# A change to a kernel

A Trainium2 kernel in raw Bass. Each change is traced through the code before it is run; then its result is given, and at the end why.

## The inputs

The reference program's inputs, by name, type and shape:

~~~text
x: float32 [128, 64, 128]
ctx_1024: float32 [128, 64, 128]
itok_BxS_0_4095: int32 [128, 64]
itok_BxS_0_511: int32 [128, 64]
L0_xattn_Wq: float32 [128, 128]
L0_xattn_bq: float32 [128]
L0_xattn_Wk: float32 [128, 128]
L0_xattn_bk: float32 [128]
L0_xattn_Wv: float32 [128, 128]
L0_xattn_bv: float32 [128]
L0_xattn_Wo: float32 [128, 128]
L0_xattn_bo: float32 [128]
L0_ffn_w1: float32 [512, 128]
L0_ffn_b1: float32 [512]
L0_ffn_w2: float32 [128, 512]
L0_ffn_b2: float32 [128]
L1_xattn_Wq: float32 [128, 128]
L1_xattn_bq: float32 [128]
L1_xattn_Wk: float32 [128, 128]
L1_xattn_bk: float32 [128]
L1_xattn_Wv: float32 [128, 128]
L1_xattn_bv: float32 [128]
L1_xattn_Wo: float32 [128, 128]
L1_xattn_bo: float32 [128]
L1_ffn_sim_matrix: float32 [128, 16]
L1_ffn_gates: float32 [16]
L1_ffn_q_proj: float32 [16, 128, 128]
L1_ffn_k_proj: float32 [16, 128, 128]
L1_ffn_v_proj: float32 [16, 128, 128]
L1_ffn_o_proj: float32 [16, 128, 128]
L2_xattn_Wq: float32 [128, 128]
L2_xattn_Wkv: float32 [16, 128]
L2_xattn_Wc: float32 [128, 128]
L2_ffn_attn_nw: float32 [128]
L2_ffn_attn_nb: float32 [128]
L2_ffn_wg: float32 [128, 8]
L2_ffn_inter_w: float32 [8, 128, 512]
L2_ffn_inter_b: float32 [8, 512]
L2_ffn_output_w: float32 [8, 512, 128]
L2_ffn_output_b: float32 [8, 128]
L2_ffn_res_inter_w: float32 [128, 512]
L2_ffn_res_inter_b: float32 [512]
L2_ffn_res_output_w: float32 [512, 128]
L2_ffn_res_output_b: float32 [128]
L2_ffn_res_coef: float32 [128, 2]
L3_xattn_kv_pos_ids: int32 [64]
L3_xattn_Wq: float32 [128, 128]
L3_xattn_Wkv: float32 [128, 256]
L3_xattn_Wo: float32 [128, 128]
L3_ffn_W_in: float32 [128, 512]
L3_ffn_b_in: float32 [512]
L3_ffn_W_out: float32 [512, 128]
L3_ffn_b_out: float32 [128]
~~~

## The kernel

This version passes the check below. Parts that the changes do not touch are left out, as marked.

~~~python
from contextlib import ExitStack
from collections import namedtuple
import concourse.bass as bass
import numpy as np
from concourse import mybir
ALU = mybir.AluOpType
ACT = mybir.ActivationFunctionType
AX_X = mybir.AxisListType.X
F32 = mybir.dt.float32
BF16 = mybir.dt.bfloat16
I32 = mybir.dt.int32
P = 128
D = 128
S = 64
H = 16
HD = D // H
TG = 4
GT = TG * P
SG = GT // S
# ... lines 20 to 39 left out
    def wait(self, n=None):
        n = self.n if n is None else n
        self.eng.wait_ge(self.sem, n if self.i is None else self.per * self.i + n)
    def close(self):
        assert self.i is None or self.per == self.n, f"a round has {self.n} steps, not {self.per}"
def wait(eng, sem, value):
    if not isinstance(value, int) or value > 0:
        eng.wait_ge(sem, value)
def settle(eng, k):
    eng.sem_inc(k.settled, 1)
def pipeline(eng, count, parts, unroll=2, behind=2):
# ... lines 51 to 89 left out
        last = dve.tensor_scalar(h[:, j, :], k.x[:, t, :], k.mv[:, t, 0:1], k.rstd[:, bass.ds(t, 1)],
                                 ALU.subtract, ALU.mult)
# ... lines 92 to 103 left out
        last = dve.bn_aggr(k.mvn[:, u, j, :], k.bn6[:, u, j, :])
# ... lines 105 to 129 left out
        last = dve.bn_aggr(k.mvn[:, par, j, :], k.bn6[:, par, j, :])
# ... lines 131 to 149 left out
        last = pe.transpose(out[:, P * j:P * j + P], src[:, j, :], k.ident[:, :])
# ... lines 151 to 187 left out
def phase_l0_attention(nc, k):
    d = k.dram
    with ExitStack() as ctx:
        def sb(name, shape, dt=F32):
            return ctx.enter_context(nc.sbuf_tensor(f"l0a_{name}", shape, dt))
# ... lines 193 to 220 left out
        def _(sp):
# ... lines 222 to 225 left out
            def load(g, m):
                wait(sp, s.v_psum, g - 1)
# ... lines 228 to 231 left out
        def _(pe):
# ... lines 233 to 237 left out
            def turn(g, m):
                pe.wait_ge(s.h_ready, g + 1)
                wait(pe, s.oT_ready, g - 1)
                four_transposes(pe, k, turn_bank, h).then_inc(s.hT_psum, 1)
# ... lines 242 to 249 left out
            def project(g, m):
                pe.wait_ge(s.oT_ready, g + 1)
                wait(pe, s.xn_ready, g)
                bias_rows(y_bank, 2)
                for j in range(TG):
                    last = pe.matmul(y_bank[:, D * j:D * j + D], oT[:, P * j:P * j + P], w[:, 3, :], start=False, stop=True,
                                     skip_group_check=True)
                last.then_inc(s.y_psum, 1)
            def keys(g, m):
# ... lines 259 to 264 left out
                last.then_inc(s.k_psum, 1)
            def queries(g, m):
# ... lines 267 to 272 left out
                last.then_inc(s.q_psum, 1)
            def weigh(g, m):
                pe.wait_ge(s.kq_ready, g + 1)
                pe.wait_ge(s.vT_ready, g + 1)
                wait(pe, s.o_ready, g)
                for q in range(SG):
                    lo = S * (q % 2)
                    last = pe.matmul(o_bank[lo:lo + S, D * (q // 2):D * (q // 2) + D], vT[:, S * q:S * q + S], kq[:, q, :],
                                     start=True, stop=True)
                last.then_inc(s.o_psum, 1)
            def values(g, m):
                wait(pe, s.vT_ready, g)
                pe.matmul(v_bank, w[:, 2, :], ctxT[:, m, :], start=True, stop=True).then_inc(s.v_psum, 1)
# ... lines 286 to 291 left out
        def _(act):
# ... lines 293 to 303 left out
            def copy_hT(g, m):
                act.wait_ge(s.hT_psum, g + 1)
                wait(act, s.q_psum, g)
                act.copy(hT[:, :], turn_bank).then_inc(s.hT_ready, 1)
            def features_k(g, m):
                act.wait_ge(s.k_psum, g + 1)
# ... lines 310 to 312 left out
            def features_q(g, m):
                act.wait_ge(s.q_psum, g + 1)
                act.activation(e[:, 0, :], q_bank, ACT.Exp)
                act.activation(r[:, 0, :], q_bank, ACT.Relu).then_inc(s.q_ready, 1)
            def copy_vT(g, m):
                act.wait_ge(s.v_psum, g + 1)
                wait(act, s.o_psum, g)
# ... lines 320 to 326 left out
        def _(pool):
            def copy_mv(g, m):
                pool.wait_ge(s.stats_ready, g + 1)
                settle(pool, k)
                pool.tensor_copy(k.mv[:, bass.ds(TG * g, TG), :], k.mvn[:, 0]).then_inc(s.mv_copied, 1)
            pipeline(pool, k.NG, [(3, copy_mv)])
        @block.vector
        def _(dve):
# ... lines 335 to 350 left out
            def mask(g, m):
                dve.wait_ge(s.kq_psum, g + 1)
                wait(dve, s.o_psum, g)
# ... lines 354 to 357 left out
            def new_x(g, m):
# ... lines 359 to 372 left out
            def divide(g, m):
                dve.wait_ge(s.o_psum, g + 1)
                dve.wait_ge(s.den_ready, g + 1)
                wait(dve, s.oT_psum, g)
                dve.tensor_tensor(o[:, :, :].rearrange("p t (h e) -> p (t h) e", e=HD), o_bank.rearrange("p (h e) -> p h e", e=HD),
                                  den[:, :].unsqueeze(2).to_broadcast([P, TG * H, HD]), ALU.mult).then_inc(s.o_ready, 1)
# ... lines 379 to 410 left out
def phase_l0_ffn(nc, k):
    d = k.dram
    FC = F0 // P
    with ExitStack() as ctx:
        def sb(name, shape, dt=F32):
            return ctx.enter_context(nc.sbuf_tensor(f"l0f_{name}", shape, dt))
# ... lines 417 to 435 left out
        half = sb("half", [P, TG])
# ... lines 437 to 442 left out
        def _(sp):
# ... lines 444 to 446 left out
            slots = EXPERTS * k.cap
# ... lines 448 to 513 left out
        def _(pool):
            pool.memset(zero[:, :], 0.0).then_inc(s.zeroed, 1)
            pool.wait_ge(s.weights, 16 * 4)
            pool.memset(half[:, :], -0.5).then_inc(s.half_ready, 1)
            pool.wait_ge(s.half_ready, 1)
            def rms2(g, par):
# ... lines 520 to 524 left out
                pool.tensor_tensor(scal[:, par, 4, :], scal[:, par, 3, :], half[:, :], ALU.pow).then_inc(s.rms2_ready, 1)
# ... lines 526 to 528 left out
        def _(dve):
# ... lines 530 to 578 left out
            def new_x(g, par):
                dve.wait_ge(s.y_psum, g + 1)
                def scaled(xn):
                    for j in range(TG):
                        last = dve.scalar_tensor_tensor(out=xn[:, j, :], in0=ps[7][:, D * j:D * j + D], scalar=scal[:, par, INV, j:j + 1],
                                                        in1=k.xb[:, par, j, :], op0=ALU.mult, op1=ALU.add)
                    last.then_inc(s.xn_ready, 1)
                x_update_dve(dve, k, s, g, par, scaled)
            pipeline(dve, k.NG, [(0, quantise_x), (1, bias), (2, quantise_h), (3, new_x)])
def attention_core(nc, k, name, r, softmax_scale, wo_name, mask=None, bo=None):
    assert k.NT % TG == 0
    with ExitStack() as ctx:
        def sb(n, shape, dt=F32):
            return ctx.enter_context(nc.sbuf_tensor(f"{name}_{n}", shape, dt))
        s = sems(nc, ctx, name, "biased xn_ready stats_chain stats_ready mv_copied weights cleared q_ready v_ready score_psum max_ready "
# ... lines 594 to 598 left out
        vbd = sb("vbd", [P, 2, 2, H // 2, 32])
# ... lines 600 to 614 left out
        def _(pool):
            pool.wait_ge(s.weights, 16 * 2)
            pool.memset(vbd[:, :, :, :, :].rearrange("p a b c d -> p (a b c d)"), 0.0).then_inc(s.cleared, 1)
# ... lines 618 to 628 left out
            def prepare_v(t, j):
                par = j % 2
                wait(pool, s.o_psum, t - 1)
                wait(pool, s.q_ready, upto(t + 3, k.NT))
                for p in range(2):
# ... lines 634 to 637 left out
                    ).then_inc(s.v_ready, 1)
                    pool.wait_ge(s.v_ready, 2 * t + 1 + p)
            def add_bias(t, j):
                if bo and j == TG - 1:
                    settle(pool, k)
                    x = k.x[:, bass.ds(t - TG + 1, TG), :]
                    pool.tensor_tensor(x, x, orow[:, :].unsqueeze(1).to_broadcast([P, TG, D]), ALU.add).then_inc(s.biased, TG)
            def copy_mv(t, j):
                if j == TG - 1:
                    pool.wait_ge(s.stats_ready, t + 1)
                    settle(pool, k)
                    pool.tensor_copy(k.mv[:, bass.ds(t - TG + 1, TG), :], k.mvn[:, 0]).then_inc(s.mv_copied, TG)
            pipeline(pool, k.NT, [(5, copy_mv), (2, add_bias), (0, prepare), (2, prepare_v)], unroll=TG)
        @block.tensor
        def _(pe):
            pe.wait_ge(s.weights, 16 * 2)
            def score(t, j):
# ... lines 655 to 669 left out
            def turn(t, j):
                par = j % 2
                pe.wait_ge(s.exp_ready, t + 1)
                wait(pe, s.pT_ready, t)
                for n in range(8):
                    last = pe.transpose(ps[4 + n // 4][:, P * (n % 4):P * (n % 4) + P],
                                        prob[:, par, 2 * n:2 * n + 2, :], k.ident[:, :])
                last.then_inc(s.pT_psum, 1)
            def weigh(t, j):
                par = j % 2
                pe.wait_ge(s.pT_ready, t + 1)
                pe.wait_ge(s.v_ready, 2 * t + 2)
# ... lines 682 to 692 left out
                last.then_inc(s.o_psum, 1)
            def project(t, j):
                pe.wait_ge(s.o_ready, t + 1)
                if j == 0:
                    wait(pe, s.xn_ready, t)
                pe.matmul(y_psum[:, j, :], oT[:, j % 2], wo[:, :], start=True, stop=True).then_inc(s.y_psum, 1)
            pipeline(pe, k.NT, [(1, score), (2, turn), (4, project), (3, weigh)], unroll=TG)
        @block.scalar
        def _(act):
            def copy_pT(t, j):
                act.wait_ge(s.pT_psum, t + 1)
                wait(act, s.o_psum, t - 1)
                act.copy(pT[:, j % 2].rearrange("p a n -> p (a n)"), k.banks[:, 4:6, :].rearrange("p a n -> p (a n)")).then_inc(s.pT_ready, 1)
            def exp(t, j):
                act.wait_ge(s.centred, t + 1)
                all_heads = prob[:, j % 2].rearrange("p a n -> p (a n)")
                act.activation(all_heads, all_heads, ACT.Exp, scale=softmax_scale).then_inc(s.exp_ready, 1)
            pipeline(act, k.NT, [(2, copy_pT), (1, exp)], unroll=TG)
        @block.vector
        def _(dve):
            dve.wait_ge(s.weights, 16 * 2)
            def centre(t, j):
                par = j % 2
                dve.wait_ge(s.score_psum, t + 1)
                dve.tensor_reduce(top[:, :].rearrange("p (a b) -> p a b", a=4), scores, AX_X, ALU.max).then_inc(s.max_ready, 1)
                dve.wait_ge(s.max_ready, t + 1)
                wait(dve, s.pT_psum, t - 1)
                dve.tensor_tensor(prob[:, par].rearrange("p (a b) n -> p a b n", a=4), scores,
                                  top[:, :].rearrange("p (a b) -> p a b", a=4).unsqueeze(3).to_broadcast([P, 4, 4, S]),
                                  ALU.subtract).then_inc(s.centred, 1)
            def normalise(t, j):
                par = j % 2
                dve.wait_ge(s.o_psum, t + 1)
                dve.reciprocal(rec[:, :], sum_psum).then_inc(s.rec_ready, 1)
                dve.wait_ge(s.rec_ready, t + 1)
                wait(dve, s.y_psum, t - 1)
                dve.tensor_tensor(oT[:, par], oT_psum, rec[:, :], ALU.mult).then_inc(s.o_ready, 1)
            def new_x(t, j):
# ... lines 731 to 756 left out
def store_v2(dve, k, r, g):
    for p in range(2):
        half = slice(64 * p, 64 * p + 64)
        out = r.v2[half, bass.ds(SG * g, SG), :].rearrange("k q (j n) -> k q j n", n=HD)
        psum = k.banks[half, 6:8, :].rearrange("k b (q j n) -> k (b q) j n", j=HD, n=2 * HD)[:, :, :, HD * p:HD * p + HD]
        last = dve.tensor_scalar(out, psum, 0.0, None, ALU.add)
# ... lines 763 to 765 left out
RING = 2 * TG
class AttentionCore:
    def __init__(self, nc, k, ctx, s, name, softmax_scale, bias=None, v_pairs=H // 2):
        def sb(n, shape, dt=F32):
            return ctx.enter_context(nc.sbuf_tensor(f"{name}_{n}", shape, dt))
# ... lines 771 to 774 left out
        self.vbd = sb("vbd", [P, 2, SG, v_pairs, 32])
# ... lines 776 to 786 left out
    def clear_v(self, pool, done):
        pool.memset(self.vbd[:, :, :, :, :].rearrange("p a b c d -> p (a b c d)"), 0.0).then_inc(done, 1)
    def score(self, pe, t, r, mask=None):
# ... lines 790 to 807 left out
    def turn(self, pe, t, r):
        s = self.s
        pe.wait_ge(s.exp_ready, t + 1)
        wait(pe, s.pT_ready, t)
        for n in range(8):
            last = pe.transpose(self.pT_banks[n // 4][:, P * (n % 4):P * (n % 4) + P],
                                self.prob[:, r % 2, 2 * n:2 * n + 2, :], self.k.ident[:, :])
        last.then_inc(s.pT_psum, 1)
    def weigh(self, pe, t, r):
        s, j, u = self.s, r % TG, r // TG
        pe.wait_ge(s.pT_ready, t + 1)
        pe.wait_ge(s.v_ready, t - j + TG)
# ... lines 820 to 830 left out
        last.then_inc(s.o_psum, 1)
    def project(self, pe, t, r):
        s, j = self.s, r % TG
        pe.wait_ge(s.o_ready, t + 1)
        if j == 0:
            wait(pe, s.xn_ready, t)
        pe.matmul(self.y_psum[:, j, :], self.oT[:, r % 2], self.wo[:, :], start=True, stop=True).then_inc(s.y_psum, 1)
    def exp(self, act, t, r):
        s = self.s
        act.wait_ge(s.centred, t + 1)
        all_heads = self.prob[:, r % 2].rearrange("p a n -> p (a n)")
        act.activation(all_heads, all_heads, ACT.Exp, scale=self.scale).then_inc(s.exp_ready, 1)
    def copy_pT(self, act, t, r):
        s = self.s
        act.wait_ge(s.pT_psum, t + 1)
        wait(act, s.o_psum, t - 1)
        act.copy(self.pT[:, r % 2].rearrange("p a n -> p (a n)"), self.k.banks[:, 2:4, :].rearrange("p a n -> p (a n)"))\
            .then_inc(s.pT_ready, 1)
    def centre(self, dve, t, r):
        s = self.s
        dve.wait_ge(s.score_psum, t + 1)
        dve.tensor_reduce(self.top[:, :], self.scores, AX_X, ALU.max).then_inc(s.max_ready, 1)
        dve.wait_ge(s.max_ready, t + 1)
        wait(dve, s.pT_psum, t - 1)
        dve.tensor_tensor(self.prob[:, r % 2], self.scores, self.top[:, :].unsqueeze(2).to_broadcast([P, H, S]),
                          ALU.subtract).then_inc(s.centred, 1)
    def normalise(self, dve, t, r):
        s = self.s
        dve.wait_ge(s.o_psum, t + 1)
        dve.reciprocal(self.rec[:, :], self.sum_psum).then_inc(s.rec_ready, 1)
        dve.wait_ge(s.rec_ready, t + 1)
        wait(dve, s.y_psum, t - 1)
        dve.tensor_tensor(self.oT[:, r % 2], self.oT_psum, self.rec[:, :], ALU.mult).then_inc(s.o_ready, 1)
    def new_x(self, dve, t, r):
# ... lines 865 to 884 left out
    def add_bias(self, pool, t, r):
        k, s = self.k, self.s
        if self.bias is not None and r % TG == TG - 1:
# ... lines 888 to 890 left out
            pool.tensor_tensor(x, x, self.bias.unsqueeze(1).to_broadcast([P, TG, D]), ALU.add).then_inc(s.biased, TG)
    def copy_mv(self, pool, t, r):
        k, s = self.k, self.s
        if r % TG == TG - 1:
            pool.wait_ge(s.stats_ready, t + 1)
            settle(pool, k)
            pool.tensor_copy(k.mv[:, bass.ds(t - TG + 1, TG), :], k.mvn[:, 0]).then_inc(s.mv_copied, TG)
    def v_slots(self, u, p):
        half = slice(64 * p, 64 * p + 64)
        return self.vbd[half, u].rearrange("k q (a e) (f n) -> k (q a) (e f) n", e=2, f=2)[:, :, 0:4:3, HD * p:HD * p + HD]
def phase_l1_attention(nc, k):
    with ExitStack() as ctx:
        def sb(name, shape, dt=F32):
            return ctx.enter_context(nc.sbuf_tensor(f"l1a_{name}", shape, dt))
        s = sems(nc, ctx, "l1a", CORE_SEMS + "var_ready std_ready rstd_ready bk_ready cleared ctx_loaded hT_psum hT_ready q_psum k_psum v_psum row_psum row_ready")
        orow = sb("orow", [P, D])
        core = AttentionCore(nc, k, ctx, s, "l1a", float(HD) ** -0.5, orow[:, :])
# ... lines 908 to 918 left out
        def _(sp):
# ... lines 920 to 925 left out
            def load(g, u):
                wait(sp, s.v_psum, TG * (g - 1))
# ... lines 928 to 931 left out
        def _(pool):
            core.clear_v(pool, s.cleared)
            pool.wait_ge(s.row_ready, 1)
            pipeline(pool, k.NT, [(8, lambda t, r: core.copy_mv(pool, t, r)), (1, lambda t, r: core.add_bias(pool, t, r))],
                     unroll=RING, behind=8)
        @block.tensor
        def _(pe):
            pe.wait_ge(s.weights, WEIGHTS)
            pe.matmul(hq_bank[:, 0:D], bv[:, 0:1].to_broadcast([P, P]), core.wo[:, :], start=True, stop=True).then_inc(s.row_psum, 1)
            pe.wait_ge(s.row_ready, 1)
            pe.wait_ge(s.cleared, 1)
            def feed(t, r):
                j, u = r % TG, r // TG
                at = t - j
                if j == 0:
                    pe.wait_ge(s.ctx_loaded, 4 * at + 16)
                    wait(pe, s.k_ready, at)
                    pe.matmul(k_bank, w[:, 1, :], ctxT[:, u, :], start=True, stop=True).then_inc(s.k_psum, TG)
                elif j == 1:
                    pe.wait_ge(s.x_read, at + TG)
                    wait(pe, s.v_ready, at)
                    four_transposes(pe, k, hq_bank, h).then_inc(s.hT_psum, TG)
                elif j == 2:
                    pe.wait_ge(s.hT_ready, at + TG)
                    pe.matmul(hq_bank, w[:, 0, :], hT[:, :], start=True, stop=True).then_inc(s.q_psum, TG)
                else:
# ... lines 958 to 962 left out
                    last.then_inc(s.v_psum, TG)
            pipeline(pe, k.NT, [(4, lambda t, r: core.score(pe, t, r, k.causalb[:, 0:S])), (5, lambda t, r: core.turn(pe, t, r)),
                                (7, lambda t, r: core.project(pe, t, r)), (6, lambda t, r: core.weigh(pe, t, r)), (0, feed)],
                     unroll=RING, behind=8)
        @block.scalar
        def _(act):
            finish_stats_act(act, k, s)
            act.wait_ge(s.bk_ready, 1)
            def spread_k(t, r, slots):
                j, u = r % TG, r // TG
                at = t - j
                act.wait_ge(s.k_psum, at + TG)
# ... lines 975 to 978 left out
            def feed(t, r):
# ... lines 980 to 983 left out
                elif j == 1:
                    act.wait_ge(s.hT_psum, at + TG)
                    wait(act, s.q_psum, at)
                    act.copy(hT[:, :], hq_bank).then_inc(s.hT_ready, TG)
                    spread_k(t, r, range(3, 6))
                elif j == 2:
                    spread_k(t, r, range(6, 8)).then_inc(s.k_ready, TG)
                    act.wait_ge(s.q_psum, at + TG)
                    act.activation(core.qT[:, u, :], hq_bank, ACT.Identity, bias=bqk[:, 0:1]).then_inc(s.q_ready, TG)
                else:
                    act.wait_ge(s.v_psum, at + TG)
                    wait(act, s.o_psum, at - TG)
                    for p in range(2):
                        half = slice(64 * p, 64 * p + 64)
                        last = act.copy(core.v_slots(u, p), hq_bank[half, :].rearrange("k (m e n) -> k m e n", e=2, n=HD))
                    last.then_inc(s.v_ready, TG)
            pipeline(act, k.NT, [(5, lambda t, r: core.copy_pT(act, t, r)), (4, lambda t, r: core.exp(act, t, r)), (0, feed)],
                     unroll=RING, behind=8)
# ... lines 1002 to 1019 left out
def first_max(dve, chain, z, count, w):
    shape = [P, z.shape[1], z.shape[2]]
    chain.wait(chain.did(dve.tensor_reduce(w.top, z, AX_X, ALU.max)))
    chain.wait(chain.did(dve.tensor_tensor(w.hot, z, w.top.unsqueeze(2).to_broadcast(shape), ALU.is_equal)))
    chain.wait(chain.did(dve.tensor_tensor(w.hot, w.hot, count.unsqueeze(1).to_broadcast(shape), ALU.mult)))
    chain.wait(chain.did(dve.tensor_reduce(w.index, w.hot, AX_X, ALU.min)))
    chain.wait(chain.did(dve.tensor_tensor(w.hot, count.unsqueeze(1).to_broadcast(shape),
                                           w.index.unsqueeze(2).to_broadcast(shape), ALU.is_equal)))
def weave(eng, count, deepest, step, unroll=2, behind=2):
# ... lines 1029 to 1040 left out
def phase_l1_ffn(nc, k):
# ... lines 1042 to 1045 left out
    with ExitStack() as ctx:
        def sb(name, shape, dt=F32):
            return ctx.enter_context(nc.sbuf_tensor(f"l1f_{name}", shape, dt))
        s = sems(nc, ctx, "l1f", X_SEMS + "weights w_chain sim_sums sim_root sigmoid norm_var norm_std h_ready hT_psum hT_ready "
                 "logit_psum g_chain gate_exp shift_ready rw_ready rwT_psum rwT_ready rw_stored "
                 "rwb0 rwb1 rwb2 rwb3 rwb4 rwb5 rwb6 rwb7 xe_ready qkv_psum q_copied v_copied "
# ... lines 1052 to 1080 left out
        def _(sp):
# ... lines 1082 to 1085 left out
            def spread(g, m):
# ... lines 1087 to 1090 left out
                for c in range(CHUNKS):
                    wait(sp, s.ae_ready, E * (g - 2) + EC * (c + 1))
                    sp.dma_start(rwb[:, m, EC * c:EC * c + EC, :],
                                 shares[bass.ds(g * E + EC * c, EC), :].unsqueeze(0).to_broadcast([P, EC, GT]))\
                        .then_inc(rwb_loaded[c], 16)
            pipeline(sp, k.NG, [(0, spread)], behind=4)
# ... lines 1097 to 1101 left out
        def _(pe):
# ... lines 1103 to 1106 left out
            def turn(g):
                pe.wait_ge(s.h_ready, g + 1)
                wait(pe, s.rw_ready, g)
                four_transposes(pe, k, h_bank, h).then_inc(s.hT_psum, 1)
# ... lines 1111 to 1119 left out
            def qkv(g, e):
                pe.wait_ge(s.xe_ready, E * g + e + 1)
                if e == 0:
                    wait(pe, s.q_copied, g)
                    wait(pe, s.v_copied, g)
# ... lines 1125 to 1130 left out
            def score(g):
                pe.wait_ge(s.q_copied, g + 1)
                wait(pe, s.ao_ready, g)
                pe.matmul(att_bank, k.identb[:, :], k.causal2b[:, :], start=True, stop=False, skip_group_check=True)
                for j in range(TG):
                    last = pe.matmul(att_bank[:, P * j:P * j + P], qT[:, P * j:P * j + P], kT[:, P * j:P * j + P],
                                     start=False, stop=True, skip_group_check=True)
                last.then_inc(s.score_psum, 1)
# ... lines 1139 to 1141 left out
            def weigh(g):
                pe.wait_ge(s.pT_ready, g + 1)
                pe.wait_ge(s.v_copied, g + 1)
                for j in range(TG):
                    last = pe.matmul(att_bank[:, P * j:P * j + P], v[:, j, :], pT[:, j, :], start=True, stop=True)
                last.then_inc(s.ao_psum, 1)
# ... lines 1148 to 1156 left out
            def step(n, m, live):
                for e in range(E):
                    if e == 1 and live(3):
                        turn_y(n - 3)
                    if e == 2 and live(0):
                        turn(n)
                    if e == 3 and live(2):
                        score(n - 2)
# ... lines 1165 to 1168 left out
                    if e == 11 and live(2):
                        weigh(n - 2)
# ... lines 1171 to 1179 left out
        def _(act):
# ... lines 1181 to 1198 left out
            def copy_qkv(g):
# ... lines 1200 to 1202 left out
                act.copy(kT[:, :], k_bank).then_inc(s.q_copied, 1)
                wait(act, s.ao_psum, g)
                act.copy(v[:, :, :].rearrange("p t c -> p (t c)"), v_bank).then_inc(s.v_copied, 1)
            def exp(g):
                act.wait_ge(s.c_ready, g + 1)
                act.activation(prob[:, :, :], prob[:, :, :], ACT.Exp, scale=float(D) ** -0.5).then_inc(s.exp_ready, 1)
            def copy_pT(g):
                act.wait_ge(s.pT_psum, g + 1)
                act.copy(pT[:, :, :].rearrange("p t n -> p (t n)"), att_bank).then_inc(s.pT_ready, 1)
# ... lines 1212 to 1219 left out
            def step(n, m, live):
                if live(0):
                    copy_hT(n, m(0))
                if live(2):
                    exp(n - 2)
                if live(0):
                    gate_exp(n)
                if live(2):
                    copy_pT(n - 2)
# ... lines 1229 to 1237 left out
        def _(dve):
            first_top, first_index, second_top, second_index, inactive, rec = (g1[:, n, :] for n in range(6))
            shifted, first_hot, second_hot, rest, active = (gw[:, n] for n in range(5))
            wide = lambda ap: ap.unsqueeze(2).to_broadcast([P, TG, E])
            every = lambda ap: ap.unsqueeze(1).to_broadcast([P, TG, E])
# ... lines 1243 to 1303 left out
            def centre(g):
                dve.wait_ge(s.score_psum, g + 1)
                sc = att_bank.rearrange("p (t n) -> p t n", n=P)
                dve.tensor_reduce(c1[:, 0, :], sc, AX_X, ALU.max).then_inc(s.c_chain, 1)
                dve.wait_ge(s.c_chain, 3 * g + 1)
                wait(dve, s.pT_psum, g)
                dve.tensor_tensor(prob[:, :, :], sc, c1[:, 0, :].unsqueeze(2).to_broadcast([P, TG, P]), ALU.subtract)\
                    .then_inc(s.c_ready, 1)
            def normalise(g):
                dve.wait_ge(s.exp_ready, g + 1)
                dve.tensor_reduce(c1[:, 1, :], prob[:, :, :], AX_X, ALU.add).then_inc(s.c_chain, 1)
                dve.wait_ge(s.c_chain, 3 * g + 2)
                dve.reciprocal(c1[:, 2, :], c1[:, 1, :]).then_inc(s.c_chain, 1)
                dve.wait_ge(s.c_chain, 3 * g + 3)
                dve.tensor_tensor(prob[:, :, :], prob[:, :, :], c1[:, 2, :].unsqueeze(2).to_broadcast([P, TG, P]), ALU.mult)\
                    .then_inc(s.p_ready, 1)
            def new_x(g, m):
                dve.wait_ge(s.yt_psum, g + 1)
                def add(xn):
                    dve.tensor_tensor(xn, k.xb[:, m], y_bank.rearrange("p (t c) -> p t c", c=D), ALU.add).then_inc(s.xn_ready, 1)
                x_update_dve(dve, k, s, g, m, add)
            def step(n, m, live):
                chain = Chain(dve, s.g_chain, n, 24)
                for e in range(E):
# ... lines 1328 to 1331 left out
                    if e == 5 and live(3):
                        new_x(n - 3, m(3))
                    if e == 7 and live(2):
                        centre(n - 2)
                    if e == 9 and live(2):
                        normalise(n - 2)
                    if 8 <= e <= 13 and live(0):
                        gate(n, chain, e - 8)
                if live(2):
                    for e in range(E):
                        weigh_ao(n - 2, m(2), e)
            weave(dve, k.NG, 3, step)
def phase_l2_attention(nc, k):
    with ExitStack() as ctx:
# ... lines 1346 to 1352 stand in the diff
        ctxT = sb("ctxT", [P, 2, GT])
        shift = sb("shift", [P, k.NT])
        h = sb("h", [P, TG, D])
        hT = sb("hT", [P, GT])
# ... lines 1357 to 1362 stand in the diff
        hot = sb("hot", [P, TG, P])
        hotT = sb("hotT", [P, GT])
        q_bank, c_bank = k.psum[6], k.psum[7]
        choice = c_bank[:, 0:TG * S].rearrange("p (t n) -> p t n", n=S)
        kvw = c_bank[:, TG * S:TG * S + TG * 2 * HD].rearrange("p (t n) -> p t n", n=2 * HD)
        WEIGHTS = 16 * 3
        block = ctx.enter_context(nc.Block())
        def at_group(part):
            return lambda t, r: part(t, r // TG) if r % TG == 0 else None
        @block.sync
        def _(sp):
            for dst, name in ((wq, "L2_xattn_WqT"), (wkv, "L2_xattn_WkvT"), (core.wo, "L2_xattn_WcT")):
                sp.dma_start(dst[:, :], k.dram[name]).then_inc(s.weights, 16)
            def load(g, u):
                wait(sp, s.kvw_ready, TG * (g - 1))
                wait(sp, s.ctx_loaded, 16 * g)
                sp.dma_start(ctxT[:, u, :], k.dram["ctxT"][:, bass.ds(g * GT, GT)]).then_inc(s.ctx_loaded, 16)
            pipeline(sp, k.NG, [(0, load)])
        @block.gpsimd
        def _(pool):
            pool.memset(hot[:, :, :].rearrange("p t n -> p (t n)"), 0.0).then_inc(s.cleared, 1)
            core.clear_v(pool, s.cleared)
            def keep_q(at, u):
# ... lines 1386 to 1392 stand in the diff
            pe.wait_ge(s.cleared, 2)
            def turn(at, u):
                pe.wait_ge(s.h_ready, at + TG)
                wait(pe, s.k_ready, at - TG)
                four_transposes(pe, k, q_bank, h).then_inc(s.hT_psum, TG)
            def queries(at, u):
                pe.wait_ge(s.hT_ready, at + TG)
                pe.matmul(q_bank, wq[:, :], hT[:, :], start=True, stop=True).then_inc(s.q_psum, TG)
# ... lines 1401 to 1407 stand in the diff
                    for b in range(2):
                        seq = slice(P * j + S * b, P * j + S * b + S)
                        last = pe.matmul(choice[S * b:S * b + S, j, :], q[:, u, seq], ctxT[:, u, seq], start=True, stop=True)
                last.then_inc(s.choice_psum, TG)
            def turn_hot(at, u):
                pe.wait_ge(s.hot_ready, at + TG)
                pe.wait_ge(s.kvw_ready, at + TG)
                four_transposes(pe, k, c_bank, hot).then_inc(s.hotT_psum, TG)
            def values(at, u):
                pe.wait_ge(s.hotT_ready, at + TG)
                for b in range(SG):
                    for p in range(2):
                        last = pe.matmul(c_bank[64 * p:64 * p + 64, HD * b:HD * b + HD], hotT[:, S * b:S * b + S], vw[:, b // 2, :],
                                         start=True, stop=True)
                last.then_inc(s.v_psum, TG)
            def keys(at, u):
                pe.wait_ge(s.hotT_ready, at + TG)
                pe.wait_ge(s.q_copied, upto(at + 2 * TG, k.NT))
                for j in range(TG):
# ... lines 1427 to 1434 stand in the diff
        def _(act):
            finish_stats_act(act, k, s)
            act.wait_ge(s.shift_ready, 1)
            def norm(at, u):
                wait(act, s.hT_psum, at)
                settle(act, k)
                for n in range(TG):
                    last = act.activation(h[:, n, :], k.x[:, bass.ds(at + n, 1), :], ACT.Identity, bias=shift[:, bass.ds(at + n, 1)],
                                          scale=k.rstd[:, bass.ds(at + n, 1)])
                last.then_inc(s.h_ready, TG)
            def copy_hT(at, u):
                act.wait_ge(s.hT_psum, at + TG)
                wait(act, s.q_psum, at)
                act.copy(hT[:, :], q_bank).then_inc(s.hT_ready, TG)
            def copy_q(at, u):
                act.wait_ge(s.q_psum, at + TG)
                wait(act, s.q_ready, at - TG)
                wait(act, s.choice_psum, at - TG)
                act.copy(q[:, u, :], q_bank).then_inc(s.q_copied, TG)
            def copy_kvw(at, u):
                act.wait_ge(s.choice_psum, at + TG)
                wait(act, s.k_psum, at)
                act.copy(vw[:, :, :], kvw[:, :, HD:2 * HD])
                act.copy(kw[:, :, :, :], kvw[:, :, 0:HD].unsqueeze(2).to_broadcast([P, TG, H, HD])).then_inc(s.kvw_ready, TG)
            def copy_hotT(at, u):
                act.wait_ge(s.hotT_psum, at + TG)
                wait(act, s.k_psum, at)
                act.copy(hotT[:, :], c_bank).then_inc(s.hotT_ready, TG)
            def spread_k(at, u, slots):
                act.wait_ge(s.k_psum, at + TG)
                wait(act, s.score_psum, at - TG)
# ... lines 1466 to 1472 stand in the diff
                                 (0, at_group(norm))], unroll=RING, behind=8)
        @block.vector
        def _(dve):
            finish_stats_dve(dve, k, s)
            dve.scalar_tensor_tensor(out=shift[:, :], in0=k.mv[:, :, 0], scalar=-1.0, in1=k.rstd[:, :], op0=ALU.mult, op1=ALU.mult)\
                .then_inc(s.shift_ready, 1)
            dve.wait_ge(s.cleared, 2)
            def choose(at, u):
                go = lambda ins: ins.then_inc(s.hot_chain, 1)
                wide = lambda ap: ap.unsqueeze(2).to_broadcast([P, TG, S])
                count = k.count128[:, S:P].unsqueeze(1).to_broadcast([P, TG, S])
                dve.wait_ge(s.kvw_ready, at + TG)
                go(dve.tensor_reduce(top[:, :], choice, AX_X, ALU.max))
                dve.wait_ge(s.hot_chain, at + 1)
                go(dve.tensor_tensor(marks[:, :, :], choice, wide(top[:, :]), ALU.is_equal))
                dve.wait_ge(s.hot_chain, at + 2)
                go(dve.tensor_tensor(marks[:, :, :], marks[:, :, :], count, ALU.mult))
                dve.wait_ge(s.hot_chain, at + 3)
                go(dve.tensor_reduce(index[:, :], marks[:, :, :], AX_X, ALU.min))
                dve.wait_ge(s.hot_chain, at + 4)
                wait(dve, s.hotT_psum, at)
                for b in range(2):
                    rows = slice(S * b, S * b + S)
                    last = dve.tensor_tensor(hot[rows, :, rows], count[rows], wide(index[:, :])[rows], ALU.is_equal)
# ... lines 1497 to 1511 stand in the diff
TWO_PI_HIGH = 6.28125
TWO_PI_LOW = 2 * np.pi - 6.28125
def l3_projections(nc, k, r):
    NP = k.NT + 1
    with ExitStack() as ctx:
        def sb(name, shape, dt=F32):
            return ctx.enter_context(nc.sbuf_tensor(f"l3p_{name}", shape, dt))
        s = sems(nc, ctx, "l3p", "var_ready std_ready rstd_ready weights t_chain angles_ready trig_ready table_ready ctx_loaded "
                 "h_ready hT_psum hT_ready q_psum q_chain q_roped qT_psum q_stored k_psum k_chain k_roped kT_psum k_stored v_psum v_stored")
# ... lines 1521 to 1528 left out
        table = sb("table", [P, 2, NP, HD])
        ctxT = sb("ctxT", [P, 2, GT])
        ctx2 = sb("ctx2", [P, 2, SG, 2, S])
# ... lines 1532 to 1539 left out
        def _(sp):
            for dst, name in ((wq, "L3_xattn_Wq2"), (wk, "L3_xattn_Wk2"), (wv, "L3_xattn_Wv"), (posi, "positions"), (segi, "segments")):
                sp.dma_start(dst[:, :], k.dram[name]).then_inc(s.weights, 16)
            def load(g, m):
                wait(sp, s.v_psum, g - 1)
# ... lines 1545 to 1551 left out
        def _(pe):
            pe.wait_ge(s.weights, 16 * 5)
            def turn(g, m):
                pe.wait_ge(s.h_ready, g + 1)
                wait(pe, s.hT_ready, g)
                wait(pe, s.q_stored, g - 2)
                four_transposes(pe, k, ps[0], h).then_inc(s.hT_psum, 1)
# ... lines 1559 to 1563 left out
            def project(g, m):
                pe.wait_ge(s.ctx_loaded, 48 * (g + 1))
                wait(pe, s.k_roped, g)
                both(4, ctxT[:, m], wk).then_inc(s.k_psum, 1)
                pe.wait_ge(s.hT_ready, g + 1)
                wait(pe, s.q_roped, g)
                both(2, hT[:, m], wq).then_inc(s.q_psum, 1)
                wait(pe, s.v_stored, g)
                for q in range(SG):
                    last = pe.matmul(ps[6 + q // 4][:, D * (q % 4):D * (q % 4) + D], ctx2[:, m, q], wv[:, :], start=True, stop=True)
                last.then_inc(s.v_psum, 1)
# ... lines 1575 to 1583 left out
            pipeline(pe, k.NG, [(0, turn), (2, turn_k), (2, turn_q), (1, project)])
        @block.scalar
        def _(act):
# ... lines 1587 to 1590 left out
            def copy_hT(g, m):
                act.wait_ge(s.hT_psum, g + 1)
                wait(act, s.q_psum, g - 1)
# ... lines 1594 to 1604 left out
        def _(dve):
# ... lines 1606 to 1614 left out
            go(dve.tensor_tensor(sin, pos[:, :].unsqueeze(2).to_broadcast([P, NP, HALF]), k.frequency.unsqueeze(1).to_broadcast([P, NP, HALF]), ALU.mult))
# ... lines 1616 to 1625 left out
            for half in range(2):
                dims = slice(HALF * half, HALF * half + HALF)
                chain.did(dve.tensor_copy(table[:, 0, :, dims], cos))
                chain.did(dve.tensor_scalar(table[:, 1, :, dims], sin, 2.0 * half - 1.0, None, ALU.mult))
# ... lines 1630 to 1633 left out
            def rope(out, bank, cos, sin, chain, done):
                for b in range(2):
                    tiles = slice(2 * b, 2 * b + 2)
                    src = ps[bank + b].rearrange("p (t a h e) -> p t a h e", t=2, a=2, e=HD)
                    for a, (trig, dst) in enumerate(((cos, out), (sin, part))):
                        for t in range(2):
                            chain.did(dve.tensor_tensor(dst[:, 2 * b + t].rearrange("p (h e) -> p h e", e=HD), src[:, t, a],
# ... lines 1641 to 1643 left out
            def rope_k(g, m):
                dve.wait_ge(s.k_psum, g + 1)
# ... lines 1646 to 1648 left out
                rope(kr, 4, *(lambda j, a=a: table[:, a, k.NT, :].unsqueeze(1).to_broadcast([P, H, HD]) for a in range(2)),
                     chain, s.k_roped)
                chain.close()
            def rope_q(g, m):
                dve.wait_ge(s.q_psum, g + 1)
# ... lines 1654 to 1656 left out
                rope(qr, 2, *(lambda j, a=a: table[:, a, bass.ds(TG * g + j, 1), :].to_broadcast([P, H, HD]) for a in range(2)),
                     chain, s.q_roped)
                chain.close()
            def store_v(g, m):
                dve.wait_ge(s.v_psum, g + 1)
                store_v2(dve, k, r, g).then_inc(s.v_stored, 1)
            pipeline(dve, k.NG, [(0, norm), (1, rope_k), (1, rope_q), (1, store_v)])
def l3_masks(nc, k, r, masks):
    with ExitStack() as ctx:
# ... lines 1666 to 1670 left out
        def _(dve):
            chain = Chain(dve, s.chain)
            chain.wait(chain.did(dve.tensor_tensor(away[:, :, :], k.count64.unsqueeze(1).to_broadcast([P, k.NT, S]),
                                                   r.segments[:, :].unsqueeze(2).to_broadcast([P, k.NT, S]), ALU.subtract)))
# ... lines 1675 to 1677 left out
def phase_l3_attention(nc, k):
    with ExitStack() as ctx:
# ... lines 1680 to 1689 left out
        def rhs(pe, t, par):
            pe.wait_ge(ready, t + 1)
            return mask_b[:, par].unsqueeze(1).to_broadcast([P, 4, S])
        attention_core(nc, k, "l3a", r, float(HD) ** -0.5, "L3_xattn_Wo", Mask(rhs=rhs, copy=copy))
# ... lines 1694 to 1698 left out
        def sb(name, shape, dt=F32):
            return ctx.enter_context(nc.sbuf_tensor(f"l3f_{name}", shape, dt))
# ... lines 1701 to 1715 left out
def l3_ffn_scales(nc, k, w):
    FC = F0 // P
    with ExitStack() as ctx:
# ... lines 1719 to 1743 left out
        def _(dve):
# ... lines 1745 to 1749 left out
            for n, m in enumerate((w.in_T, w.wout)):
                whole = m[:, :, :]
                wide = lambda ap: ap.unsqueeze(2).to_broadcast([P, FC, D])
# ... lines 1753 to 1777 left out
def l3_ffn_up(nc, k, w):
    FC = F0 // P
    with ExitStack() as ctx:
        def sb(name, shape, dt=F32):
            return ctx.enter_context(nc.sbuf_tensor(f"l3u_{name}", shape, dt))
# ... lines 1783 to 1790 left out
        def _(pe):
            def turn(g, m):
                pe.wait_ge(s.h_ready, g + 1)
                wait(pe, s.split_ready, g - 1)
                four_transposes(pe, k, ps[m], h[:, m]).then_inc(s.hT_psum, 1)
# ... lines 1796 to 1802 left out
            pipeline(pe, k.NG, [(0, turn), (1, up)])
# ... lines 1804 to 1849 left out
def l3_ffn_down(nc, k, w):
    FC = F0 // P
    with ExitStack() as ctx:
        def sb(name, shape, dt=F32):
            return ctx.enter_context(nc.sbuf_tensor(f"l3d_{name}", shape, dt))
# ... lines 1855 to 1880 left out
        def _(dve):
# ... lines 1882 to 1890 left out
            def new_x(g, m):
                dve.wait_ge(s.y_psum, g + 1)
                dve.wait_ge(s.xb_ready, g + 1)
                wait(dve, s.stored, 16 * (g - 1))
                dve.scalar_tensor_tensor(out=k.xn[:, m], in0=ps[m].rearrange("p (t c) -> p t c", c=D), scalar=w.inv[:, 1:2],
                                         in1=k.xb[:, m], op0=ALU.mult, op1=ALU.add).then_inc(s.xn_ready, 1)
            pipeline(dve, k.NG, [(0, quantise), (1, new_x)])
EXPERTS = 8
# ... lines 1899 to 1901 left out
        def sb(name, shape, dt=F32):
            return ctx.enter_context(nc.sbuf_tensor(f"l2f_{name}", shape, dt))
# ... lines 1904 to 1912 left out
def l2_ffn_gate(nc, k, w):
# ... lines 1914 to 1916 left out
    with ExitStack() as ctx:
        def sb(name, shape, dt=F32):
            return ctx.enter_context(nc.sbuf_tensor(f"l2g_{name}", shape, dt))
# ... lines 1920 to 1928 left out
        both = sb("both", [P, k.NT])
# ... lines 1930 to 1941 left out
        one = sb("one", [P, 6, TG])
# ... lines 1943 to 1959 left out
        def _(pool):
# ... lines 1961 to 1969 left out
            def copy_mv(g, m):
                pool.wait_ge(s.stats_ready, g + 1)
                settle(pool, k)
                pool.tensor_copy(k.mv[:, bass.ds(TG * g, TG), :], k.mvn[:, m % 2]).then_inc(s.mv_copied, 1)
# ... lines 1974 to 1977 left out
        def _(pe):
            pe.wait_ge(s.weights, 16 * 7)
            pe.wait_ge(s.consts_ready, 2)
            def turn(g, m):
                pe.wait_ge(s.h_ready, g + 1)
                wait(pe, s.aT_ready, g)
                four_transposes(pe, k, a_bank, h[:, m]).then_inc(s.aT_psum, 1)
# ... lines 1985 to 2003 left out
            def count(g, m):
                pe.wait_ge(s.hot_ready, g + 1)
# ... lines 2006 to 2020 left out
        def _(act):
# ... lines 2022 to 2029 left out
            def exp(g, m):
                act.wait_ge(s.shift_ready, g + 1)
                act.activation(gates[:, m % 2].rearrange("p a b -> p (a b)"), gates[:, m % 2].rearrange("p a b -> p (a b)"), ACT.Exp)\
                    .then_inc(s.gate_exp, 1)
# ... lines 2034 to 2041 left out
        def _(dve):
# ... lines 2043 to 2082 left out
            def gate(g, m):
# ... lines 2084 to 2102 left out
                dve.tensor_tensor(chosen, count.unsqueeze(1).to_broadcast([P, TG, EXPERTS]), wide(V(3), EXPERTS), ALU.is_equal)\
                    .then_inc(s.hot_ready, 1)
                dve.wait_ge(s.hot_ready, g + 1)
# ... lines 2106 to 2110 left out
            def slots(g, m):
# ... lines 2112 to 2131 left out
            def new_x(g, m):
# ... lines 2133 to 2150 left out
def l2_ffn_experts(nc, k, w):
# ... lines 2152 to 2155 left out
    with ExitStack() as ctx:
        def sb(name, shape, dt=F32):
            return ctx.enter_context(nc.sbuf_tensor(f"l2e_{name}", shape, dt))
# ... lines 2159 to 2181 left out
        def _(pe):
            def turn(n, m):
                pe.wait_ge(s.rows_loaded, 16 * (n + 1))
                wait(pe, s.rT_ready, n)
                for j in range(CT):
                    last = pe.transpose(ps[0][:, P * j:P * j + P], rows[:, m % 2, j, :], k.ident)
                last.then_inc(s.rT_psum, 1)
# ... lines 2189 to 2218 left out
        def _(dve):
            def bias(n, m):
                dve.wait_ge(s.y_psum, n + 1)
                wait(dve, s.stored, 16 * (n - 1))
                dve.tensor_tensor(y[:, m % 2], ps[2 + m % 2][:, 0:CT * D].rearrange("p (t c) -> p t c", c=D),
                                  b2[:, expert(m), :].unsqueeze(1).to_broadcast([P, CT, D]), ALU.add).then_inc(s.y_ready, 1)
# ... lines 2225 to 2301 left out
    at, columns = 0, {}
# ... lines 2303 to 2307 left out
    NT = tokens // P
    with ExitStack() as ctx:
        k = Core()
        k.dram, k.NT, k.NG = dram, NT, NT // TG
# ... lines 2312 to 2337 left out
        k.before = constant("before")
# ... lines 2339 to 2432 left out
~~~

## The check

Each version is built for the chip and then run in the instruction-level simulator with its race detector on. The run must end, and the outputs must be finite and agree with the reference within bounds. A version can fail by a data race, a semaphore race, a deadlock, NaN or inf, wrong values, a read of memory that it has not written, or a refusal by the build. The simulator fills memory that was never written with NaN and refuses most reads of bytes that still belong to an earlier tile. The race detector takes semaphore waits and drains, with what follows from them, as order. Queue order serves between TensorE's matmuls and transposes, except in the row-tile case below; on another engine it does not order a compute instruction's write after an earlier compute instruction's read, whatever the distance. It also counts as data races, when nothing orders them, two engines on one PSUM bank and 32-partition quadrant, reads included; two matmuls from different row tiles of one tiling mode into one bank and quadrant; and two Pool instructions in which different Q7 cores both read or both write the same 16 partitions, the cores being counted from each operand's start partition. A wait on an engine's compute instruction covers its earlier compute instructions. Most reads of SBUF or PSUM bytes last written under another tensor's name are refused, padding included.

## Change 1, to the kernel above

~~~diff
--- before.py
+++ after.py
@@ -1346,7 +1346,7 @@
         def sb(name, shape, dt=F32):
             return ctx.enter_context(nc.sbuf_tensor(f"l2c_{name}", shape, dt))
         s = sems(nc, ctx, "l2a", CORE_SEMS + "var_ready std_ready rstd_ready cleared shift_ready ctx_loaded h_ready hT_psum hT_ready "
-                 "q_psum q_copied choice_psum hot_chain hot_ready kvw_ready hotT_psum hotT_ready k_psum v_psum")
+                 "q_psum q_copied choice_psum hot_chain hot_ready kvw_ready hotT_psum hotT_ready k_psum v_psum v_copied")
         core = AttentionCore(nc, k, ctx, s, "l2a", float(HD) ** -0.5, v_pairs=2)
         wq = sb("wq", [P, D])
         wkv = sb("wkv", [P, 2 * HD])
@@ -1357,6 +1357,7 @@
         q = sb("q", [P, 2, GT])
         kw = sb("kw", [P, TG, H, HD])
         vw = sb("vw", [P, TG, HD])
+        v = sb("v", [P, 2, SG, HD])
         top = sb("top", [P, TG])
         index = sb("index", [P, TG])
         marks = sb("marks", [P, TG, S])
@@ -1386,7 +1387,7 @@
                 pool.wait_ge(s.q_copied, at + TG)
                 wait(pool, s.score_psum, at - TG)
                 pool.tensor_copy(core.qT[:, u, :], q[:, u, :]).then_inc(s.q_ready, TG)
-            pipeline(pool, k.NT, [(15, lambda t, r: core.copy_mv(pool, t, r)), (9, at_group(keep_q))], unroll=RING, behind=8)
+            pipeline(pool, k.NT, [(16, lambda t, r: core.copy_mv(pool, t, r)), (9, at_group(keep_q))], unroll=RING, behind=8)
         @block.tensor
         def _(pe):
             pe.wait_ge(s.weights, WEIGHTS)
@@ -1401,7 +1402,7 @@
             def choose(at, u):
                 pe.wait_ge(s.q_copied, at + TG)
                 pe.wait_ge(s.ctx_loaded, 4 * at + 16)
-                wait(pe, s.v_ready, at)
+                wait(pe, s.v_copied, at)
                 for j in range(TG):
                     pe.matmul(kvw[:, j, :], ctxT[:, u, P * j:P * j + P], wkv[:, :], start=True, stop=True)
                 for j in range(TG):
@@ -1427,8 +1428,8 @@
                     last = pe.matmul(q_bank[:, P * j:P * j + P], kw[:, j].rearrange("p h n -> p (h n)"), hotT[:, P * j:P * j + P],
                                      start=True, stop=True)
                 last.then_inc(s.k_psum, TG)
-            pipeline(pe, k.NT, [(11, lambda t, r: core.score(pe, t, r)), (12, lambda t, r: core.turn(pe, t, r)),
-                                (14, lambda t, r: core.project(pe, t, r)), (13, lambda t, r: core.weigh(pe, t, r)),
+            pipeline(pe, k.NT, [(12, lambda t, r: core.score(pe, t, r)), (13, lambda t, r: core.turn(pe, t, r)),
+                                (15, lambda t, r: core.project(pe, t, r)), (14, lambda t, r: core.weigh(pe, t, r)),
                                 (3, at_group(turn)), (4, at_group(queries)), (5, at_group(choose)), (7, at_group(turn_hot)),
                                 (8, at_group(values)), (9, at_group(keys))], unroll=RING, behind=8)
         @block.scalar
@@ -1466,7 +1467,7 @@
                 for n in slots:
                     last = act.activation(core.kbd[:, u, n, :], q_bank, ACT.Copy, scale=k.headmask8[:, n:n + 1])
                 return last
-            pipeline(act, k.NT, [(12, lambda t, r: core.copy_pT(act, t, r)), (11, lambda t, r: core.exp(act, t, r)),
+            pipeline(act, k.NT, [(13, lambda t, r: core.copy_pT(act, t, r)), (12, lambda t, r: core.exp(act, t, r)),
                                  (3, at_group(copy_hT)), (4, at_group(copy_q)), (5, at_group(copy_kvw)), (7, at_group(copy_hotT)),
                                  (9, at_group(lambda at, u: spread_k(at, u, range(0, 4)))),
                                  (10, at_group(lambda at, u: spread_k(at, u, range(4, 8)).then_inc(s.k_ready, TG))),
@@ -1497,15 +1498,19 @@
                 last.then_inc(s.hot_ready, TG)
             def store_v(at, u):
                 dve.wait_ge(s.v_psum, at + TG)
+                wait(dve, s.v_ready, at - TG)
+                dve.tensor_copy(v[:, u].rearrange("p q n -> p (q n)"), c_bank[:, 0:SG * HD]).then_inc(s.v_copied, TG)
+            def spread_v(at, u):
+                dve.wait_ge(s.v_copied, at + TG)
                 wait(dve, s.o_psum, at - TG)
                 for p in range(2):
                     half = slice(64 * p, 64 * p + 64)
                     slots = core.vbd[half, u].rearrange("k q e (f n) -> k q (e f) n", f=2)[:, :, 0:4:3, HD * p:HD * p + HD]
-                    last = dve.tensor_copy(slots, c_bank[half, 0:SG * HD].rearrange("k (q n) -> k q n", n=HD).unsqueeze(2)
-                                           .to_broadcast([64, SG, 2, HD]))
+                    last = dve.tensor_copy(slots, v[half, u].unsqueeze(2).to_broadcast([64, SG, 2, HD]))
                 last.then_inc(s.v_ready, TG)
-            pipeline(dve, k.NT, [(11, lambda t, r: core.centre(dve, t, r)), (13, lambda t, r: core.normalise(dve, t, r)),
-                                 (14, lambda t, r: core.new_x(dve, t, r)), (6, at_group(choose)), (8, at_group(store_v))],
+            pipeline(dve, k.NT, [(12, lambda t, r: core.centre(dve, t, r)), (14, lambda t, r: core.normalise(dve, t, r)),
+                                 (15, lambda t, r: core.new_x(dve, t, r)), (6, at_group(choose)), (8, at_group(store_v)),
+                                 (10, at_group(spread_v))],
                      unroll=RING, behind=8)
 HALF = HD // 2
 LOOKBACK = 4
~~~

### Trace

1. Hunks in order.
- Semaphore list: adds `v_copied`.
- New SBUF tensor `l2c_v`, `[P, 2, SG, HD]` F32, 2*8*8*4 = 512 bytes per partition.
- Pool: `copy_mv` lag 15 to 16.
- PE `choose`: its wait on `v_ready` becomes one on `v_copied`, value `at`, guarding `c_bank` (psum[7]).
- PE: score/turn/project/weigh go from 11/12/14/13 to 12/13/15/14.
- ACT: copy_pT/exp go from 12/11 to 13/12.
- DVE: `store_v` now copies `c_bank[:, 0:64]` to `v[:, u]`; new `spread_v`, lag 10, copies `v` into `core.vbd`; centre/normalise/new_x go to 12/14/15.

2. Are the new operands legal? `v[:, u].rearrange("p q n -> p (q n)")` is [128, 64] and `c_bank[:, 0:SG * HD]` is [128, 64]; one PSUM input on VectorE with an SBUF output is allowed by the Trainium skill's PSUM page. For `spread_v`, `vbd[half, u]` is [64, 8, 2, 32]; with f=2 it becomes [64, 8, 4, 16], then `0:4:3` and 8 columns give [64, 8, 2, 8]. The input `v[half, u].unsqueeze(2)` broadcasts to [64, 8, 2, 8]. Shapes agree, and both sides start on partition 0 or 64. The name `l2c_v` matches no printed tensor of the phase. Growth of 512 bytes is small and the total cannot be formed.

3. Is every byte of `v` written before its read? `values` writes, for b = 0..7 and p = 0, 1, `c_bank[64*p:64*p+64, 8*b:8*b+8]`, so all 128 partitions and columns 0..63. `store_v` waits `dve.wait_ge(s.v_psum, at + TG)`, with `v_psum` on the last matmul. It then fills all 64 elements of `v[:, u]`. `spread_v` begins `dve.wait_ge(s.v_copied, at + TG)`: for at=0 the value is 4, reached by the first copy only. The same-engine read after write is thus covered by a semaphore, one of the things that by the Trainium skill's VectorE page remove the stale read.

4. Can `v[:, u]` be overwritten while `spread_v` still reads it? Slot u alternates, so group at=8 reuses the slot of at=0. `wait(dve, s.v_ready, at - TG)` is 4 at at=8, and `spread_v(0)` brings `v_ready` to 4. At at=4 the value is 0 and skipped; slot 1 is fresh. At at=16 the value is 12, met by `spread_v(8)`. The two copies in `spread_v` share one increment on the second, and a wait on it covers the first.

5. Can PE reuse `c_bank` too early? The old wait meant "the vbd store has ended", which included the PSUM read. Now the only PSUM read is the copy carrying `v_copied`. `choose(4)` waits `v_copied` >= 4, after `store_v(0)`; `choose(8)` waits 8. No later instruction for that group reads `c_bank`, since `spread_v` reads SBUF. Within a group, ACT `copy_kvw` waits `choice_psum`, DVE `choose` waits `kvw_ready`, `turn_hot` waits `hot_ready` and `kvw_ready`, `copy_hotT` waits `hotT_psum`, `values` waits `hotT_ready`, `store_v` waits `v_psum`. One engine at a time is on bank 7, so there is no collision.

6. Did the old `v_ready` wait protect anything else? `hotT` is overwritten by `copy_hotT`, which waits `k_psum` >= at; `keys(at-4)` follows `values(at-4)` on PE (lags 9 and 8), and the TensorE page has matmuls completing in program order. `vw` and `kw` are overwritten by `copy_kvw`, behind the same `wait(act, s.k_psum, at)`. `ctxT` is behind `kvw_ready`. Nothing is left bare.

7. Is `vbd[u]` safe? The reader `weigh` waits `pe.wait_ge(s.v_ready, t - j + TG)`. The rewrite at at=8 waits `o_psum` >= 4, meaning tiles 0..3, all users of slot 0, are weighed. The zeros come from `clear_v`; `dve.wait_ge(s.cleared, 2)` stands before the DVE pipeline. `o_psum` at-TG was the old bound, now moved with the write it guards.

8. Deadlock: take a part with lag L to run tile t at step t + L, as the printed lists suggest; the body of `pipeline` is left out. DVE `spread_v(at)` at step at+10 needs tile at-5 weighed, PE step at+9. `weigh(t)` at t+14 needs `v_ready` of its group from DVE step at+10, at most t+10, and `pT_ready` from ACT step t+13. `turn` at t+13 needs `exp_ready` from t+12. `exp` and `centre` share step t+12 with `score`; `score` stands first on PE in a step, `centre` first on DVE, while on ACT `copy_pT` stands ahead of `exp` and needs only `turn`, fed by the previous step's `exp`. `normalise` at t+14 needs `weigh` of the same step; on PE the parts ahead of that are score, turn and project. `project(t)` at t+15 needs `normalise` of t+14, and `xn_ready` >= t from `new_x(t-1)` at t+14. `new_x` at t+15 needs `project` of that step.

9. The group parts: `choose(at)` on PE at at+5 needs `store_v(at-4)`, DVE step at+4. `store_v` there needs `values(at-4)`, the same step on PE, which needs `copy_hotT` of ACT step at+3. `store_v(at)` at at+8 needs `spread_v(at-8)`, DVE step at+2. `spread_k(at)` and `keep_q(at)` at at+9 need score of tile at-5, PE step at+7; that needs `k_ready` of group at-8, ACT step at+2. Every wait points to an earlier step, or to an earlier-placed part of the same one. No cycle appears.

10. Was every core part shifted? PE four, ACT two, DVE three, Pool `copy_mv`: all plus one. `copy_mv(t)` at t+16 needs `stats_ready` from `new_x` at t+15, the same one-step distance as before. `add_bias` is not in this phase (`bias=None`). Is lag 16 acceptable with `unroll=RING` = 8? The l1 phase has lag 8, also a whole multiple of 8; lines 51 to 89 are left out, and nothing printed bars it.

11. Semaphore use: `v_copied` is raised only by `store_v`, by 4, on one queue; `v_ready` only by `spread_v`. Counts at the last group end at NT in both, and no wait exceeds NT: `choose` waits at most NT-4, `spread_v` NT. No different increments can meet one wait.

12. Weighing: no fault follows from the printed lines. The riskiest new access is the write of `v[:, u]` over a slot still being spread, closed by `wait(dve, s.v_ready, at - TG)`; next comes PE's reuse of `c_bank`, closed by `wait(pe, s.v_copied, at)`. What remains uncertain is the unseen `pipeline` body with the deeper lag, and the unseen SBUF total. The forecast is that the version will pass.

Verdict before the run: it passes the check (chance of passing: 90 in 100).

### Result

The version passed the check.

## Why change 1 passed

A near version failed with a data race:

~~~text
RaceCondition: Serialization hazard (Pool instruction with Q7 core 4 reading SBUF partitions 64-79 then Pool instruction with Q7 core 0 reading SBUF partitions 64-79): the earlier instruction is Pool instruction #188 and engine Pool is only synchronized with Pool instructions through #187 when the current instruction issues; two Q7 cores both reading, or both writing, the same 16 SBUF partitions at the same time can corrupt data and hang the Pool engine (seen on trn2 hardware). Make the Pool engine wait for the earlier instruction's completion before it issues the current one.
Earlier instruction:
[cut]
~~~

From that version to this one:

~~~diff
--- before.py
+++ after.py
@@ -1388,14 +1388,5 @@
                 wait(pool, s.score_psum, at - TG)
                 pool.tensor_copy(core.qT[:, u, :], q[:, u, :]).then_inc(s.q_ready, TG)
-            def spread_v(at, u):
-                pool.wait_ge(s.v_copied, at + TG)
-                wait(pool, s.o_psum, at - TG)
-                for p in range(2):
-                    half = slice(64 * p, 64 * p + 64)
-                    slots = core.vbd[half, u].rearrange("k q e (f n) -> k q (e f) n", f=2)[:, :, 0:4:3, HD * p:HD * p + HD]
-                    last = pool.tensor_copy(slots, v[half, u].unsqueeze(2).to_broadcast([64, SG, 2, HD]))
-                last.then_inc(s.v_ready, TG)
-            pipeline(pool, k.NT, [(16, lambda t, r: core.copy_mv(pool, t, r)), (9, at_group(keep_q)), (10, at_group(spread_v))],
-                     unroll=RING, behind=8)
+            pipeline(pool, k.NT, [(16, lambda t, r: core.copy_mv(pool, t, r)), (9, at_group(keep_q))], unroll=RING, behind=8)
         @block.tensor
         def _(pe):
@@ -1510,6 +1501,15 @@
                 wait(dve, s.v_ready, at - TG)
                 dve.tensor_copy(v[:, u].rearrange("p q n -> p (q n)"), c_bank[:, 0:SG * HD]).then_inc(s.v_copied, TG)
+            def spread_v(at, u):
+                dve.wait_ge(s.v_copied, at + TG)
+                wait(dve, s.o_psum, at - TG)
+                for p in range(2):
+                    half = slice(64 * p, 64 * p + 64)
+                    slots = core.vbd[half, u].rearrange("k q e (f n) -> k q (e f) n", f=2)[:, :, 0:4:3, HD * p:HD * p + HD]
+                    last = dve.tensor_copy(slots, v[half, u].unsqueeze(2).to_broadcast([64, SG, 2, HD]))
+                last.then_inc(s.v_ready, TG)
             pipeline(dve, k.NT, [(12, lambda t, r: core.centre(dve, t, r)), (14, lambda t, r: core.normalise(dve, t, r)),
-                                 (15, lambda t, r: core.new_x(dve, t, r)), (6, at_group(choose)), (8, at_group(store_v))],
+                                 (15, lambda t, r: core.new_x(dve, t, r)), (6, at_group(choose)), (8, at_group(store_v)),
+                                 (10, at_group(spread_v))],
                      unroll=RING, behind=8)
 HALF = HD // 2
~~~

The easiest place to break is the engine that runs `spread_v`. Its two copies work on `v[half, u]` with `half` starting at partition 0, then at 64. In the near version they were `pool.tensor_copy`. In a Pool compute instruction the Q7 cores count from the operand's start partition, so the second copy has core 0 read partitions 64-79. That fits the later instruction of the message. A copy from partition 0 over all 128 partitions has core 4 on 64-79, which fits the earlier one: likely `keep_q`, whose `pool.tensor_copy(core.qT[:, u, :], q[:, u, :])` comes one step before in the printed lags (the message is cut). The near `spread_v` waited for `v_copied` and `o_psum`, and not for that copy's `q_ready`.

The deciding rule comes from the check and the message. The Trainium skill's GPSIMD page adds that consecutive Pool instructions are no barrier between cores.

Here the line is `last = dve.tensor_copy(slots, v[half, u]...`. VectorE has no Q7 cores, and the printed Pool work of this phase starts at partition 0 throughout. The data order holds through `dve.wait_ge(s.v_copied, at + TG)`, `wait(dve, s.o_psum, at - TG)` and `wait(dve, s.v_ready, at - TG)`; bank 7 is guarded by `wait(pe, s.v_copied, at)`.

On a chip. No chip run of this version is shown, and a pass in the simulator leaves that open.

The trace in hindsight. The forecast was right. Steps 3 to 5 and 7 decided it: they close `v`, `c_bank` and `vbd` with printed waits, and their counts recount correctly. Step 8 is false where it says `copy_pT` "needs only `turn`": it also has `wait(act, s.o_psum, t - 1)`. That asks for `weigh(t-2)`, step t+12, before `copy_pT(t)` at t+13, so its conclusion stands. Steps 8 to 10 rested on the left-out body of `pipeline`, and the `new_x` distances on left-out lines. The pass settles the open doubts over the lag of 16 and the space. The trace did not consider what the half-partition copies would mean on Pool, which this version avoids.

To carry over. When a copy over a partition half that starts at 64 is given to an engine, check whether that engine is Pool: Q7 cores count from the operand's start, so a neighbouring full-width Pool copy from partition 0 needs a completion wait between them.
